# A change to a kernel

A Trainium2 kernel in raw Bass. Each change is traced through the code before it is run; then its result is given, and at the end why.

## The inputs

The reference program's inputs, by name, type and shape:

~~~text
x: float32 [6250, 256]
src: int32 [206250]
dst: int32 [206250]
edge_attr_3: float32 [206250, 3]
L0_gnn_W: float32 [256, 256]
L0_gnn_a_src: float32 [8, 32]
L0_gnn_a_dst: float32 [8, 32]
L0_gnn_edge_W: float32 [256, 3]
L0_gnn_edge_b: float32 [256]
L0_gnn_bias: float32 [256]
L0_mix_Wqkv: float32 [768, 256]
L0_mix_bqkv: float32 [768]
L0_mix_Wproj: float32 [256, 256]
L0_mix_bproj: float32 [256]
L0_mix_temperature: float32 [1, 8, 1, 1]
L0_ffn_Wr: float32 [256, 8]
L0_ffn_br: float32 [8]
L0_ffn_W1: float32 [8, 256, 256]
L0_ffn_b1: float32 [8, 256]
L0_ffn_g1: float32 [8, 256]
L0_ffn_be1: float32 [8, 256]
L0_ffn_m1: float32 [8, 256]
L0_ffn_v1: float32 [8, 256]
L0_ffn_W2: float32 [8, 256, 256]
L0_ffn_b2: float32 [8, 256]
L0_ffn_g2: float32 [8, 256]
L0_ffn_be2: float32 [8, 256]
L0_ffn_m2: float32 [8, 256]
L0_ffn_v2: float32 [8, 256]
L0_ffn_Wo: float32 [8, 256, 256]
L0_ffn_bo: float32 [8, 256]
~~~

## The kernel

This version passes the check below. Parts that the changes do not touch are left out, as marked.

~~~python
import numpy as np
import concourse.bass as bass
import concourse.mybir as mybir
from contextlib import ExitStack
F32 = mybir.dt.float32
BF16 = mybir.dt.bfloat16
I32 = mybir.dt.int32
ALU = mybir.AluOpType
ACT = mybir.ActivationFunctionType
AX = mybir.AxisListType.X
P = 128
C = 256
H = 8
HD = C // H
# ... lines 15 to 32 left out
GE = TG * P
WN = P // 2
KW = 8
# ... lines 36 to 38 left out
def wait(eng, sem, value):
    if not (isinstance(value, int) and value <= 0):
        eng.wait_ge(sem, value)
# ... lines 42 to 45 left out
def before(eng, sem, k, u, inc=1):
# ... lines 47 to 83 left out
def led(eng, n, first, ahead, last):
    def one(i, k, u, more=True):
# ... lines 86 to 117 left out
    def sb(self, name, shape, dt=F32):
        return self.stack.enter_context(self.nc.sbuf_tensor(self.tag + name, shape, dt))
# ... lines 120 to 131 left out
def stage_start(nc, dims, ins, keep, scr):
    NT, N, T, S, NJ, NW = (dims[n] for n in ("NT", "N", "T", "S", "NJ", "NW"))
# ... lines 134 to 139 left out
    KS = 2 * KW
    NX = 7
    XB = NT // NX
    R, RT, RP, LAG, FR = 6, 3, 8, 5, 4
    V, A, PE = nc.vector, nc.scalar, nc.tensor
    x_all, ident = keep["x_all"], keep["ident"]
    with ExitStack() as st:
# ... lines 147 to 190 left out
        chain = s.sb("chain", [NW, 2, 2 * KS])
# ... lines 192 to 242 left out
        turned_ = s.sem("turned")
# ... lines 244 to 265 left out
        with nc.Block() as block:
            @block.sync
            def _(sp):
# ... lines 269 to 282 left out
                for i in range(NT + LAG):
# ... lines 284 to 288 left out
                    if i >= LAG:
                        d = i - LAG
                        sp.wait_ge(part2, d + 1)
                        for b in range(2):
                            sp.dma_start(scr["dst_parts"][2 * d + b].rearrange("c n w -> n c w"), parts[b * WN:(b + 1) * WN, d % RP]).then_inc(d_stored[d % RP], 16)
# ... lines 294 to 307 left out
                for u in range(RP):
                    sp.wait_ge(d_stored[u], 32 * len(range(u, NT, RP)))
# ... lines 310 to 313 left out
            def _(pool):
# ... lines 315 to 323 left out
                def at(b):
                    return bass.IndirectOffsetOnAxis(ap=tcol_i[0:SP, b:b + 1], axis=0)
                def features(b):
                    wait(pool, f_split[2], b - FR + 1)
                    pool.indirect_dma_start(out=feats[0:SP, b % FR, :], out_offset=None, in_=ins["edge_f"], in_offset=at(b)).then_inc(f_in[b % FR], 16)
# ... lines 329 to 332 left out
                for b in range(SB):
                    pool.indirect_dma_start(out=got[0:SP, b, :], out_offset=None, in_=ins["dst_rows"], in_offset=at(b)).then_inc(dst_in, 16)
# ... lines 335 to 337 left out
                pool.dma_start(scr["turns"][:, 0:KS].unsqueeze(0), trow_i.rearrange("p (w k) -> p w k", k=KS)).then_inc(turns_out, 16)
                pool.dma_start(scr["turns"][:, KS:2 * KS].unsqueeze(0), jrow_i.rearrange("p (w k) -> p w k", k=KS)).then_inc(turns_out, 16)
                for b in range(2, FR):
                    features(b)
                for b in range(SB):
                    pool.wait_ge(rel_made, b + 1)
                    pool.indirect_dma_start(out=got[0:SP, b, 0:GE], out_offset=None, in_=ins["src_rows"], in_offset=at(b)).then_inc(src_in, 16)
# ... lines 345 to 349 left out
                pool.dma_start(fl[:], scr["flags"].rearrange("(w k) x -> w k x", k=KS)).then_inc(flags_in, 16)
# ... lines 351 to 353 left out
                pool.dma_start(scr["chain"].rearrange("w a k -> w (a k)"), chain[:].rearrange("w a k -> w (a k)")).then_inc(stored, 16)
# ... lines 355 to 373 left out
            def _(pe):
# ... lines 375 to 398 left out
                def turn_rows(b):
# ... lines 400 to 408 left out
                    last.then_inc(turned_, 1)
# ... lines 410 to 427 left out
            def _(act):
                act.wait_ge(var_made, 1)
                A.activation(t1[:], var[:], ACT.Sqrt).then_inc(std_made, 1)
                def put(i):
                    act.wait_ge(xt_done, i + 1)
                    A.copy(x_all[:, i, :].rearrange("p (c n) -> p c n", c=2), ps_t[i % RT][:]).then_inc(xnT_made, 1)
                def first_part(i):
                    u = i % RP
                    act.wait_ge(hs_made, i + 1)
                    wait(act, d_stored[u], 32 * (i // RP))
                    A.copy(parts[:, u, 0, 0:C].rearrange("p (h d) -> p h d", d=HD), heads[:, i % R, :, 1:VE]).then_inc(part0, 1)
                def second_part(i):
                    act.wait_ge(rest1, i + 1)
                    A.copy(parts[:, i % RP, 1, 0:C], rest[:, i % RP, :]).then_inc(part1, 1)
                def split(b, part):
# ... lines 443 to 447 left out
                    A.copy(f_parts[0:SP, b % 4, part * EF:(part + 1) * EF, :], feats[0:SP, b % FR].rearrange("p (f e) -> p f e", e=GE)).then_inc(f_split[part], 1)
                put(0)
                put(1)
                for i in range(NT + 2):
# ... lines 452 to 454 left out
                    if i < NT:
# ... lines 456 to 458 left out
                        A.copy(hs[:, u, :], ps_h[i % RT][:, 0:SRC_W]).then_inc(hs_made, 1)
# ... lines 460 to 465 left out
                    if 10 <= i < 10 + 2 * SB and i % 2 == 0:
                        b = (i - 10) // 2
                        act.wait_ge(turned_, b + 1)
                        A.activation(edge_rel[:, :, b, :].rearrange("p q t -> p t q"), ps_r[b % 2][:, :, 0:SP], ACT.Copy, scale=-1.0).then_inc(rel_put, 1)
            @block.vector
            def _(dve):
# ... lines 472 to 499 left out
                V.tensor_tensor(f[:], f1[:], keep["iota_p"][0:NJ, :], ALU.add).then_inc(f_made, 1)
# ... lines 501 to 520 left out
                V.scalar_tensor_tensor(out=var[:], in0=var[:], scalar=1.0 / C, in1=t0[:], op0=ALU.mult, op1=ALU.add).then_inc(var_made, 1)
# ... lines 522 to 528 left out
                V.tensor_tensor(b_mix, b_mix, ps_b, ALU.add).then_inc(opened, 1)
# ... lines 530 to 532 left out
                def normalise(i):
                    wait(dve, xt_done, i - R + 1)
                    V.tensor_scalar(xn[:, i % R, :], x_all[:, i, :], keep["rstd"][:, i:i + 1], keep["nmr"][:, i:i + 1],
                                    ALU.mult, ALU.add).then_inc(xn_made, 1)
                def middle(i):
                    u = i % RP
                    dve.wait_ge(part0, i + 1)
                    wait(dve, part2, i - RP + 1)
                    V.tensor_tensor(rest[:, u, :].rearrange("p (h d) -> p h d", d=HD), heads[:, i % R, :, 1:VE],
                                    parts[:, u, 0, 0:C].rearrange("p (h d) -> p h d", d=HD), ALU.subtract).then_inc(rest1, 1)
                def low(i):
                    u = i % RP
                    dve.wait_ge(part1, i + 1)
                    V.tensor_tensor(parts[:, u, :, C:HALF], rest[:, u, :].rearrange("p (c n) -> p c n", c=2),
                                    parts[:, u, 1, 0:C].rearrange("p (c n) -> p c n", c=2), ALU.subtract).then_inc(part2, 1)
# ... lines 548 to 592 left out
                def chains():
# ... lines 594 to 599 left out
                    V.memset(chain[:, :, KS:KS + 1], NEG).then_inc(chain_made, 1)
# ... lines 601 to 605 left out
                def places(b):
                    if b == 0:
                        dve.wait_ge(turns_out, 32)
                    dve.wait_ge(turned_, SB + b + 1)
                    V.tensor_copy(edge_idx[:, :, b, :].rearrange("p q t -> p t q"), ps_r[b % 2][:, :, 0:SP]).then_inc(idx_put, 1)
                def remainder(b, part):
                    dve.wait_ge(f_split[part], b + 1)
                    x = feats[0:SP, b % FR].rearrange("p (f e) -> p f e", e=GE)
                    V.tensor_tensor(x, x, f_parts[0:SP, b % 4, part * EF:(part + 1) * EF, :], ALU.subtract).then_inc(f_left[part], 1)
# ... lines 615 to 655 left out
def stage_kv(nc, dims, ins, keep, scr):
    NT, N = dims["NT"], dims["N"]
    V, A, PE = nc.vector, nc.scalar, nc.tensor
    RF, TD = 4, 2 * TG
    NA = dims["NA"]
    RL, GL = HD + 1 + HD, HD + 1
    HH = H // 2
    with ExitStack() as st:
# ... lines 664 to 668 left out
        fac = s.sb("fac", [P, 2, 2 * H])
# ... lines 670 to 679 left out
        ps_g = [s.ps(f"ps_g{c}", [P, 512]) for c in range(2)]
# ... lines 681 to 694 left out
        fac_made = s.sem("fac_made")
# ... lines 696 to 713 left out
        with nc.Block() as block:
            @block.scalar
            def _(act):
                def put_q(i):
                    act.wait_ge(qt_done, i + 1)
                    A.copy(keep["qT"][:, :, i * P:(i + 1) * P], turned[i % 2]).then_inc(qT_made, 1)
                def squares(i):
# ... lines 721 to 723 left out
                    A.activation(sq[:, u, :], ps_qk[u][:], ACT.Square).then_inc(sq_made, 1)
                def values(i):
# ... lines 726 to 728 left out
                    if i == NT - 1:
                        A.activation(vv[:, u, :], ps_v[u][:, 0:C], ACT.Copy, scale=keep["in_range"][:, 0:1]).then_inc(vv_made, 1)
                    else:
                        A.copy(vv[:, u, :], ps_v[u][:, 0:C]).then_inc(vv_made, 1)
                def roots(i):
# ... lines 734 to 737 left out
                    A.activation(nrm[:, u, H:2 * H], ssq[:, u, H:2 * H], ACT.Sqrt).then_inc(nrm_made, 1)
                def queries(i):
                    u = i % 2
                    act.wait_ge(fac_made, i + 1)
# ... lines 742 to 747 left out
                def put_k(i):
# ... lines 749 to 751 left out
                    A.copy(ps_k[:, u, :].rearrange("p (h d) -> p h d", h=H), kp[:, u, :, KO:KO + HD]).then_inc(k_put, 1)
                def own_squares(i):
                    u = i % 2
                    act.wait_ge(k_made, i + 1)
                    A.activation(kp[:, u, :, DUOS:DUOS + HD], kp[:, u, :, KO:KO + HD], ACT.Square).then_inc(r0_made, 1)
# ... lines 757 to 773 left out
                for c in range(2):
                    A.copy(gsb[:, c, :], ps_g[c][:, 0:DUOS]).then_inc(g_put, 1)
# ... lines 776 to 857 left out
            def _(dve):
# ... lines 859 to 866 left out
                def factors(i):
                    u = i % 2
                    dve.wait_ge(nrm_made, i + 1)
                    wait(dve, q_made, i - 1)
                    V.scalar_tensor_tensor(out=fac[:, u, :], in0=nrm[:, u, :], scalar=NORM_EPS, in1=keep["c_out"][:], op0=ALU.max, op1=ALU.mult).then_inc(f_raw, 1)
                def invert(i):
                    u = i % 2
                    dve.wait_ge(f_raw, i + 1)
                    V.reciprocal(fac[:, u, :], fac[:, u, :]).then_inc(fac_made, 1)
                    if i == NT - 1:
                        dve.wait_ge(fac_made, NT)
                        V.tensor_scalar(fac[:, u, :], fac[:, u, :], keep["in_range"][:, 0:1], None, ALU.mult).then_inc(masked, 1)
                def keys(i):
                    u = i % 2
                    dve.wait_ge(fac_made, i + 1)
# ... lines 882 to 924 left out
                V.tensor_copy(rsb[:], ps_r[:, 0:2 * RL + 2 * GL]).then_inc(r_put, 1)
# ... lines 926 to 929 left out
                def spread(v):
# ... lines 931 to 944 left out
            def _(pool):
                pool.wait_ge(idx_in, 16)
                for q in range(NA):
                    u = q % RF
                    wait(pool, rows_kept[u], 16 * (q // RF))
                    for m in range(TD):
                        at = pre_turn(dims, q) * TD + m
                        wait(pool, summed, (q * TD + m) * NT // (NA * TD) - 1)
                        pool.indirect_dma_start(out=rows[:, u, m, :], out_offset=None, in_=scr["src_table"],
                                                in_offset=bass.IndirectOffsetOnAxis(ap=idx[:, at:at + 1], axis=0)).then_inc(rows_in[u], 16)
# ... lines 955 to 966 left out
def stage_mix(nc, dims, ins, keep, scr):
    NT, N, NP, NA = dims["NT"], dims["N"], dims["NP"], dims["NA"]
# ... lines 969 to 973 left out
    RF, TD, FR = 4, 2 * TG, 3
    HH = H // 2
    V, A, PE = nc.vector, nc.scalar, nc.tensor
    qT = keep["qT"]
    with ExitStack() as st:
# ... lines 979 to 1024 left out
        with nc.Block() as block:
# ... lines 1026 to 1038 left out
            def _(pool):
                pool.wait_ge(idx_in, 16)
                for q in range(NP - NA):
                    u = q % RF
                    wait(pool, rows_kept[u], 16 * (q // RF))
                    for m in range(TD):
                        at = pre_turn(dims, NA + q) * TD + m
                        wait(pool, weighed, (q * TD + m) * 4 * U // ((NP - NA) * TD) - 2)
                        pool.indirect_dma_start(out=rows[:, u, m, :], out_offset=None, in_=scr["src_table"],
                                                in_offset=bass.IndirectOffsetOnAxis(ap=idx[:, at:at + 1], axis=0)).then_inc(rows_in[u], 16)
            @block.tensor
            def _(pe):
# ... lines 1051 to 1079 left out
                for u in range(U + 2):
                    c, n = span(u)
                    due = tiles_due(u)
                    for b in range(4):
# ... lines 1084 to 1093 left out
                        elif u < U:
                            weigh(u, b - 1)
            @block.scalar
            def _(act):
                def own_squares(u):
                    c, n = span(u)
                    wait(act, weighed, 4 * (u - 2) + 1)
                    A.activation(own[:, u % 2, :], qT[:, c, n], ACT.Square).then_inc(own_made, 1)
                own_squares(0)
                for u in range(U + 3):
                    for b in range(4):
                        if u < U:
# ... lines 1106 to 1108 left out
                            for f in range(2):
                                A.activation(feats[0:FB, g % FR, 2 * f:2 * f + 2, :], ps_s[0:FB, 2 * f:2 * f + 2, 0:W], ACT.Square).then_inc(feat_made, 1)
# ... lines 1111 to 1123 left out
            def _(dve):
                def quadratic(u):
# ... lines 1126 to 1128 left out
                    V.scalar_tensor_tensor(out=pq[:], in0=ps_x[:, 0:W], scalar=keep["ls"][:, c:c + 1], in1=qT[:, c, n],
                                           op0=ALU.add, op1=ALU.mult).then_inc(pq_made, 1)
# ... lines 1131 to 1137 left out
                    V.tensor_scalar(den[:], den[:], QK_SCALE ** 4 * N, None, ALU.add).then_inc(den_made, 1)
# ... lines 1139 to 1147 left out
                def divide(u):
# ... lines 1149 to 1152 left out
                    V.scalar_tensor_tensor(out=ynT[:, hb // 2 % 2, c, hb % 2 * W:(hb % 2 + 1) * W], in0=ps_n[u % 2][:, 0:W], scalar=keep["v0"][:, c:c + 1],
                                           in1=rd[:, u % 2, :], op0=ALU.add, op1=ALU.mult).then_inc(yn_made, 1)
                def residual(i):
# ... lines 1156 to 1158 left out
                    V.tensor_tensor(xr[:, sb % 2, t, :], ps_o[:, 0:C], xr[:, sb % 2, t, :], ALU.add).then_inc(res_made, 1)
# ... lines 1160 to 1169 left out
def plan_dims(N, E):
    NT = -(-N // P)
    NJ = 2 * NT
    T = -(-E // GE)
    D = -(-(T + NJ - 1) // 4) * 2
    S = 2 * D + (-2 * D) % (2 * KW)
    assert NT % 2 == 1 and NT % 7 == 0 and E < T * GE and S <= 1024 and S % 8 == 0 and NJ <= P
    return dict(N=N, E=E, NT=NT, NJ=NJ, T=T, S=S, D=D, NW=S // (2 * KW), NP=D * PRE_TURNS // PRE_OF, NA=D * PRE_TURNS // PRE_OF * KV_TURNS // KV_OF)
def pre_before(dims, d):
    return d * dims["NP"] // dims["D"]
def is_pre(dims, d):
    return pre_before(dims, d + 1) > pre_before(dims, d)
def pre_turn(dims, q):
    return -(-(q + 1) * dims["D"] // dims["NP"]) - 1
def lay_out(a):
    a = {n: np.asarray(v) for n, v in a.items()}
    N, E = a["x"].shape[0], a["src"].shape[0]
    d = plan_dims(N, E)
    NT, T = d["NT"], d["T"]
# ... lines 1189 to 1205 left out
    own = np.eye(2 * KW, dtype=np.float32)[turn_]
    o["turn_of"] = np.concatenate([own, own[:, ::-1]], axis=1)
# ... lines 1208 to 1218 left out
    both = eye[i_] + eye[j_]
# ... lines 1220 to 1238 left out
    last = np.full(-(-T // P) * P, 1 << 20, np.int32)
# ... lines 1240 to 1254 left out
def stage_edges(nc, dims, ins, keep, scr):
    D, NW, NJ, T = dims["D"], dims["NW"], dims["NJ"], dims["T"]
    KS = 2 * KW
    TD = 2 * TG
    ED = 2 * GE
    LAG = KW + 3
    R = 15
    RL = 3
    RP = 2
    V, A, PE = nc.vector, nc.scalar, nc.tensor
    sums = keep["sums"]
    with ExitStack() as st:
        s = Kit(nc, st, "s_")
        FR = 3 + 3 * EP
        head_of = s.sb("head_of", [P, H])
        head_row = s.sb("head_row", [H, P])
        turn_of = s.sb("turn_of", [P, 2, KS])
        head_sum = s.sb("head_sum", [P, 60])
        perm = s.sb("perm", [P, P])
        a_dst = s.sb("a_dst", [P, 2])
        p64 = s.sb("p64", [P, 1])
        high = s.sb("high", [P, 1])
        one = s.sb("one", [P, 1])
        ones8 = s.sb("ones8", [H, P])
        w_rows = keep["w_rows"]
        rows = s.sb("rows", [P, R, TD, SRC_W])
# ... lines 1281 to 1287 stand in the diff
        idx_w = s.sb("idx_w", [P, 3, KS * TG], I32)
        rel_w = s.sb("rel_w", [P, 3, KS * TG])
        pen_w = s.sb("pen_w", [P, 2, 3 * GE + 2], BF16)
        chain_w = s.sb("chain_w", [H, 2, 2, 2 * KS])
        a_win = s.sb("a_win", [P, 2, TG, P])
        leak = s.sb("leak", [P, GE])
        sc = s.sb("sc", [P, GE])
        run_f = s.sb("run_f", [P, GE])
        seg = s.sb("seg", [P, GE])
        ends = s.sb("ends", [P, 2, KS])
        runs = s.sb("runs", [H, 2, 2 * KS + 1])
        carry = s.sb("carry", [H, 2 * KS])
        gap = s.sb("gap", [H, 1])
        gain = s.sb("gain", [H, 1])
        gain8 = s.sb("gain8", [H, H])
        picked = s.sb("picked", [P, 2, KS])
        cfb = s.sb("cfb", [P, 2])
        prob = s.sb("prob", [P, GE])
        a_w = s.sb("a_w", [P, KW, TD, H])
        first = s.sb("first", [P, 2, 2])
        fac = s.sb("fac", [P, H])
        ps_d = s.ps("ps_d", [P, 2, ED])
        ps_f = s.ps("ps_f", [P, 2, ED])
# ... lines 1311 to 1313 left out
        ps_p, ps_g = ps_x[:, 0:GE], ps_x[:, GE + 4 * KS:GE + 4 * KS + H]
        ps_end, ps_c = ps_x[0:H, GE:GE + 2 * KS], ps_x[:, GE + 2 * KS:GE + 4 * KS]
# ... lines 1316 to 1323 left out
        table_in = s.sem2("table_in", RL)
        feat_in = s.sem2("feat_in", RP)
        rel_in = s.sem2("rel_in", RP)
# ... lines 1327 to 1331 left out
        hot_made = s.sem("hot_made")
        spread = [s.sem("spread_a"), s.sem("spread_b")]
# ... lines 1334 to 1341 left out
        ends_made = s.sem("ends_made")
        ends_done = s.sem("ends_done")
        chained = s.sem("chained")
        kept = s.sem("kept")
        carry_made = s.sem("carry_made")
        gap_made = s.sem("gap_made")
        gain_made = s.sem("gain_made")
# ... lines 1349 to 1356 left out
        turned_ = s.sem("turned")
        a_made = s.sem("a_made")
        first_hot = s.sem("first_hot")
        first_made = s.sem("first_made")
        fac_made = s.sem("fac_made")
# ... lines 1362 to 1367 left out
        scaled = s.sem("scaled")
        def win(d):
            return d // KW, d % KW
        def rows_due(d):
            return 16 * TD * sum(not is_pre(dims, x) for x in range(d % R, d + 1, R))
        with nc.Block() as block:
            @block.sync
            def _(sp):
                for t, n in ((head_of, "head_of"), (head_row, "head_row"), (head_sum, "head_sum"), (a_dst, "a_dst"), (perm, "perm")):
                    sp.dma_start(t[:], ins[n]).then_inc(c_in, 16)
                sp.dma_start(turn_of[:].rearrange("p a k -> p (a k)"), ins["turn_of"]).then_inc(c_in, 16)
                def load_turns(w):
                    wait(sp, added, KS * (w - 3))
                    sp.dma_start(turns_w[:, w % 4, :], scr["turns"][w:w + 1, :]).then_inc(turns_in[w % 4], 16)
                    wait(sp, awin_made, KW * (w - 2))
                    sp.dma_start(idx_w[:, w % 3, :], scr["edge_idx"][:, w * KS * TG:(w + 1) * KS * TG]).then_inc(idx_in[w % 3], 16)
                def load_window(w):
                    wait(sp, hote_made, KW * (w - 2))
                    sp.dma_start(rel_w[:, w % 3, :], scr["edge_rel"][:, w * KS * TG:(w + 1) * KS * TG]).then_inc(relw_in[w % 3], 16)
                    wait(sp, tops_made, w - 1)
                    for b in range(4):
                        v = scr["pen_rows"][KS * w:KS * (w + 1), :].rearrange("(k s) e -> s k e", s=2)[b % 2]
                        sp.dma_start(pen_w[32 * b:32 * (b + 1), w % 2, :], v.unsqueeze(1).to_broadcast([KW, 4, 3 * GE + 2])).then_inc(pen_in[w % 2], 16)
                    wait(sp, carry_made, w - 1)
# ... lines 1392 to 1398 stand in the diff
                def load(d):
                    w, k = win(d)
                    u = d % RL
                    if k == 0:
                        sp.wait_ge(turns_in[w % 4], 16 * (w // 4 + 1))
                    for sub in range(2):
                        i = KS + 2 * k + sub
                        j = sp.value_load(turns_w[0:1, w % 4, i:i + 1], min_val=0, max_val=NJ - 1)
                        if sub == 0:
                            wait(sp, spread[1], d - RL + 1)
                        sp.dma_start(table[:, u, sub, :], row(scr["dst_parts"], j).rearrange("o c n w -> (o c n) w")).then_inc(table_in[u], 16)
# ... lines 1410 to 1415 left out
                for d in range(D):
                    w, k = win(d)
# ... lines 1418 to 1422 left out
                    if k == 1 and w + 1 < NW:
                        load_turns(w + 1)
            @block.gpsimd
            def _(pool):
                for d in range(D):
                    w, k = win(d)
# ... lines 1429 to 1434 left out
                    for m in range(TD):
                        pool.indirect_dma_start(out=rows[:, d % R, m, :], out_offset=None, in_=scr["src_table"],
                                                in_offset=bass.IndirectOffsetOnAxis(ap=idx_w[:, w % 3, k * TD + m:k * TD + m + 1], axis=0)).then_inc(rows_in[d % R], 16)
            @block.tensor
            def _(pe):
                pe.wait_ge(set_up, 1)
                pe.wait_ge(c_in, 16 * 6)
                def encode(d):
                    pe.wait_ge(feat_in[d // 2 % RP], 16 * (d // 2 // RP + 1))
                    wait(pe, enc_made, d)
                    for c in range(2):
# ... lines 1446 to 1464 stand in the diff
                    if k == 0:
                        wait(pe, sc_made, w)
                    for c in range(2):
                        pe.wait_ge(prod_made[c], d + 1)
                    for c in range(2):
                        for sub in range(2):
                            b = 2 * c + sub
                            last = PE.matmul(ps_s[32 * b:32 * (b + 1), :], head_sum[:, 28 - 4 * k:60 - 4 * k], enc[:, d % 2, c, sub * GE:(sub + 1) * GE],
                                             start=(k == 0), stop=False, skip_group_check=True)
                    last.then_inc(reduced, 1)
                def add_src(w):
                    pe.wait_ge(awin_made, min(D, KW * (w + 1)))
                    for t in range(TG):
                        last = PE.matmul(ps_s[:, t * P:(t + 1) * P], a_win[:, w % 2, t, :], keep["ident"][:], start=False, stop=True, skip_group_check=True)
                    last.then_inc(x_done, 1)
                def aggregate(d):
                    w, k = win(d)
                    if k > 0:
                        j = pe.value_load(turns_w[0:1, w % 4, KS + 2 * k:KS + 2 * k + 1], min_val=0, max_val=NJ - 1)
# ... lines 1484 to 1487 left out
                    if k > 0:
                        PE.matmul(ps_a[:, 0, 0:SRC_W], keep["ident"][:], sums[:, bass.ds(j, 1), :].rearrange("p o w -> p (o w)"),
                                  start=True, stop=False, skip_group_check=True)
                    for sub in range(2):
                        for t in range(TG):
                            last = PE.matmul(ps_a[t * WN:(t + 1) * WN, sub, 0:SRC_W], hot_e[:, d % 3, 2 * sub + t, :], rows[:, d % R, 2 * sub + t, :],
                                             start=(sub == 1 or k == 0), stop=True, skip_group_check=True)
                        last.then_inc(summed[sub], 1)
                encode(0)
                for tau in range(D + LAG + 1):
                    w, k = win(tau)
                    if tau < D:
                        spread_out(tau)
                    if k == 0 and w > 0:
                        if w <= NW:
                            add_src(w - 1)
                    if tau + 1 < D:
                        encode(tau + 1)
                    if k == 1 and 0 < w <= NW:
                        pe.wait_ge(ends_made, w)
                        wait(pe, weighed, tau - LAG)
                        wait(pe, a_made, w - 1)
                        wait(pe, fac_made, w - 2)
                        PE.matmul(ps_end, head_of[:], ends[:].rearrange("p a k -> p (a k)"), start=True, stop=True).then_inc(ends_done, 1)
                    if k == 2 and 0 < w <= NW:
                        pe.wait_ge(carry_made, w)
                        wait(pe, weighed, tau - LAG)
                        PE.matmul(ps_c, head_row[:], carry[:], start=True, stop=True).then_inc(carry_done, 1)
                    if tau >= LAG + 1:
                        aggregate(tau - LAG - 1)
                    if k == 3 and 0 < w <= NW:
                        pe.wait_ge(prob_made, w)
                        wait(pe, weighed, KW * (w - 1))
                        for t in range(TG):
                            PE.matmul(ps_p.rearrange("p (k s t x) -> p t k s x", s=2, t=TG, x=H)[:, t], prob[:, t * P:(t + 1) * P], perm[:],
                                      start=True, stop=True, skip_group_check=True)
                        pe.wait_ge(gain8_made, w)
                        PE.matmul(ps_g, ones8[:], gain8[:], start=True, stop=True).then_inc(turned_, 1)
                    if tau < D:
                        reduce(tau)
            @block.scalar
            def _(act):
                def rectify(d):
                    act.wait_ge(enc_done, d + 1)
                    wait(act, reduced, d - 1)
                    A.activation(enc[:, d % 2], ps_f[:], ACT.Relu).then_inc(enc_made, 1)
                def take_src(d):
                    w, k = win(d)
                    if is_pre(dims, d):
                        q = pre_before(dims, d)
                        act.wait_ge(kept_in[q % RQ], 16 * (q // RQ + 1))
                    else:
                        act.wait_ge(rows_in[d % R], rows_due(d))
                    if k == 0:
                        wait(act, x_done, w - 1)
                    A.copy(a_win[:, w % 2].rearrange("p t (c s k h) -> p s t c k h", c=2, s=2, k=KW)[:, :, :, :, k, :].rearrange("p s t c h -> p s t c h"),
                           rows[:, d % R].rearrange("p (s t) (c h e) -> p s t c h e", s=2, c=2, e=VE)[:, :, :, :, :, 0]).then_inc(awin_made, 1)
                def leaked(w):
# ... lines 1546 to 1554 stand in the diff
                    act.wait_ge(gain_made, w + 1)
                    A.activation(gain8[:], keep["ident"][0:H, 0:H], ACT.Copy, scale=gain[:, 0:1]).then_inc(gain8_made, 1)
                def by_edge(w):
                    act.wait_ge(turned_, w + 1)
                    wait(act, exps_put, KW * w)
                    A.copy(a_w[:].rearrange("p k m h -> p (k m h)"), ps_p).then_inc(a_made, 1)
                def put_exps(d):
                    w, k = win(d)
                    act.wait_ge(a_made, w + 1)
                    act.wait_ge(awin_made, d + 1)
                    A.copy(rows[:, d % R].rearrange("p t (h e) -> p t h e", e=VE)[:, :, :, 0], a_w[:, k]).then_inc(exps_put, 1)
                def one_hot(d):
                    w, k = win(d)
# ... lines 1568 to 1570 left out
                    for m in range(TD):
                        A.activation(hot_e[:, d % 3, m, :], keep["iota_row"][:, 0:WN], ACT.Abs, bias=rel_w[:, w % 3, k * TD + m:k * TD + m + 1]).then_inc(dist_made, 1)
                    act.wait_ge(dist_made, TD * (d + 1))
                    A.activation(hot_e[:, d % 3], hot_e[:, d % 3], ACT.Relu, scale=-1.0, bias=one[:, 0:1]).then_inc(hote_made, 1)
                def put_back(d):
                    w, k = win(d)
                    j = act.value_load(turns_w[0:1, w % 4, KS + 2 * k:KS + 2 * k + 1], min_val=0, max_val=NJ - 1)
                    act.wait_ge(summed[0], d + 1)
                    A.copy(sums[:, bass.ds(j, 1), :].rearrange("p o w -> p (o w)"), ps_a[:, 0, 0:SRC_W]).then_inc(added, 1)
                rectify(0)
                for tau in range(D + LAG + 1):
# ... lines 1582 to 1587 stand in the diff
                        rectify(tau + 1)
                    d = tau - LAG - 1
                    if 0 <= d and win(d)[1] > 0:
                        put_back(d)
# ... lines 1592 to 1598 stand in the diff
                        one_hot(tau - LAG + 1)
            @block.vector
            def _(dve):
                V.memset(feat[0:3], 1.0).then_inc(cleared, 1)
                V.memset(ones8[:], 1.0)
                V.memset(one[:], 1.0)
                V.memset(runs[:], NEG)
                V.tensor_scalar(high[:], keep["iota_p"][:], float(WN), float(WN), ALU.is_ge, ALU.mult).then_inc(cleared, 1)
                dve.wait_ge(cleared, 2)
# ... lines 1608 to 1623 stand in the diff
                        dve.wait_ge(spread[c], d + 1)
                        V.scalar_tensor_tensor(out=enc[:, d % 2, c, :], in0=enc[:, d % 2, c, :], scalar=a_dst[:, c:c + 1], in1=ps_d[:, c, :],
                                               op0=ALU.add, op1=ALU.mult).then_inc(prod_made[c], 1)
                def scores(w):
                    dve.wait_ge(leak_made, w + 1)
                    wait(dve, prob_made, w)
                    V.tensor_tensor(sc[:], ps_s[:], leak[:], ALU.max).then_inc(sc_made, 1)
                def forwards(w):
                    dve.wait_ge(pen_in[w % 2], 64 * (w // 2 + 1))
                    dve.wait_ge(sc_made, w + 1)
                    V.tensor_tensor_scan(run_f[:], pen_w[:, w % 2, 0:GE], sc[:], NEG, ALU.add, ALU.max).then_inc(run_made, 1)
                def back(w):
                    dve.wait_ge(run_made, w + 1)
# ... lines 1637 to 1645 stand in the diff
                    dve.wait_ge(chain_in[u], 16 * (w // 2 + 1))
                    wait(dve, kept, w)
                    V.tensor_tensor_scan(runs[:, u, 1:2 * KS + 1], chain_w[:, u, 0, :], ps_end, runs[:, u, 0:1], ALU.add, ALU.max).then_inc(chained, 1)
# ... lines 1649 to 1659 stand in the diff
                def pick_sum(w):
                    dve.wait_ge(picked_made, w + 1)
                    V.reduce_sum(cfb[:], picked[:], AX).then_inc(cfb_made, 1)
                def lead(w):
                    dve.wait_ge(cfb_made, w + 1)
                    V.scalar_tensor_tensor(out=seg[:], in0=pen_w[:, w % 2, GE + 1:2 * GE + 1], scalar=cfb[:, 0:1], in1=seg[:], op0=ALU.add, op1=ALU.max).then_inc(led_made, 1)
                def shift(w):
                    dve.wait_ge(led_made, w + 1)
                    V.scalar_tensor_tensor(out=seg[:], in0=pen_w[:, w % 2, 2 * GE + 1:3 * GE + 1], scalar=cfb[:, 1:2], in1=seg[:], op0=ALU.add, op1=ALU.max).then_inc(tops_made, 1)
# ... lines 1669 to 1676 stand in the diff
                    V.tensor_tensor(y, y, fac[:].unsqueeze(2).to_broadcast([P, H, VE]), ALU.mult).then_inc(scaled, 1)
                def add(d, sub):
                    w, k = win(d)
                    i = KS + 2 * k + sub
                    j = dve.value_load(turns_w[0:1, w % 4, i:i + 1], min_val=0, max_val=NJ - 1)
                    if sub == 0 and k == 0 and w > 0:
                        rescale(w, j)
                        dve.wait_ge(scaled, w)
                    dve.wait_ge(summed[sub], d + 1)
                    wait(dve, added, 2 * d + sub)
                    y = sums[:, bass.ds(j, 1), :].rearrange("p o w -> p (o w)")
                    V.tensor_tensor(y, ps_a[:, sub, 0:SRC_W], y, ALU.add).then_inc(added, 1)
                def weigh(d):
                    w, k = win(d)
                    dve.wait_ge(a_made, w + 1)
                    v = rows[:, d % R].rearrange("p t (h e) -> p t h e", e=VE)[:, :, :, 1:VE]
# ... lines 1693 to 1698 stand in the diff
                    if tau < D:
# ... lines 1700 to 1707 stand in the diff
                        dve.wait_ge(cleared, 2 + LAG)
                    chain = k if 0 < w <= NW else KW
                    if chain == 1:
                        chain_runs(w - 1)
                    elif chain == 2:
                        pick(w - 1)
                    if tau >= LAG + 1 and win(tau - LAG - 1)[1] == 0:
                        add(tau - LAG - 1, 0)
                    if chain == 0:
                        forwards(w - 1)
                    elif chain == 1:
                        carry_on(w - 1)
                    elif chain == 2:
                        pick_sum(w - 1)
                    if 0 <= tau - LAG < D and chain != 3:
# ... lines 1723 to 1730 stand in the diff
                        add(tau - LAG - 1, 1)
                    if chain == 0:
                        both_ends(w - 1)
                    elif chain == 2:
                        shift(w - 1)
                    elif chain == 3:
                        weigh(tau - LAG)
        s.free()
def stage_combine(nc, dims, ins, keep, scr):
    NT = dims["NT"]
    SB = 7
    NG = NT // SB
    R = 3
    LATE = 2 * SB + R + 2
    V, A, PE = nc.vector, nc.scalar, nc.tensor
    sums, norm = keep["sums"], keep["norm"]
    x1, gate, xT = keep["y_all"], keep["gate"], keep["xT"]
    with ExitStack() as st:
# ... lines 1749 to 1796 left out
        with nc.Block() as block:
# ... lines 1798 to 1815 left out
            def _(dve):
# ... lines 1817 to 1836 left out
                def residual(i):
# ... lines 1838 to 1841 left out
                    V.tensor_tensor(x1[:, i, :], agg[:, i % 2, :], x1[:, i, :], ALU.add).then_inc(x1_made, 1)
# ... lines 1843 to 1845 left out
                def add_means(g):
                    b = batch(g)
                    dve.wait_ge(stats_made, SB * (g + 1))
                    V.tensor_tensor(apart[:, b], stats[:, b, 1], stats[:, b, 4], ALU.subtract).then_inc(apart_made, 1)
                    V.tensor_tensor(total[:, b], stats[:, b, 1], stats[:, b, 4], ALU.add).then_inc(total_made, 1)
                def within(g):
                    b = batch(g)
                    V.scalar_tensor_tensor(out=var[:, b], in0=stats[:, b, 2], scalar=C * LN_EPS, in1=stats[:, b, 5], op0=ALU.add, op1=ALU.add).then_inc(within_made, 1)
# ... lines 1854 to 1857 left out
                def variance(g):
# ... lines 1859 to 1861 left out
                    V.scalar_tensor_tensor(out=var[:, b], in0=var[:, b], scalar=1.0 / C, in1=apart[:, b], op0=ALU.mult, op1=ALU.add).then_inc(var_made, 1)
# ... lines 1863 to 1866 left out
                def offset(g):
# ... lines 1868 to 1871 left out
                for i in range(NT + 2):
# ... lines 1873 to 1877 left out
                    if g >= 0:
                        if j == 0:
                            add_means(g)
                        elif j == 1:
                            within(g)
                        elif j == 2:
                            variance(g)
                        elif j == 4:
# ... lines 1886 to 1888 left out
                    elif i == NT:
                        residual(NT - 1)
                    if g >= 0:
                        if j == 1:
                            between(g)
                        elif j == 5:
                            offset(g)
# ... lines 1896 to 1901 left out
                offset(g)
                dve.wait_ge(norm_in, 160)
                for q in "12":
                    V.tensor_scalar(norm["v" + q][:], norm["v" + q][:], BN_EPS, None, ALU.add).then_inc(veps_made, 1)
                for q in "12":
                    link(V.tensor_tensor(norm["b" + q][:], norm["b" + q][:], norm["m" + q][:], ALU.subtract))
                for m, q in enumerate("12"):
# ... lines 1909 to 1912 left out
                    link(V.tensor_tensor(norm["b" + q][:], norm["b" + q][:], norm["be" + q][:], ALU.add))
# ... lines 1914 to 1918 left out
                V.tensor_tensor(lg, lg, top[:].unsqueeze(2).to_broadcast([P, NT, EXPERTS]), ALU.subtract).then_inc(shifted, 1)
# ... lines 1920 to 1924 left out
            def _(act):
                def normalise(i):
                    A.activation(xT[:, :, i * P:(i + 1) * P], x1[:, i, :].rearrange("p (c n) -> p c n", c=2), ACT.Identity, scale=rstd[:, i:i + 1], bias=nmr[:, i:i + 1]).then_inc(xn_made, 1)
                def put(i):
                    act.wait_ge(turned_x, i + 1)
                    A.copy(xT[:, :, i * P:(i + 1) * P], ps_t[i % 2][:]).then_inc(xT_made, 1)
                def root(g):
                    act.wait_ge(var_made, g + 1)
                    A.activation(var[:, batch(g)], var[:, batch(g)], ACT.Sqrt).then_inc(std_made, 1)
# ... lines 1934 to 1942 left out
                for m, q in enumerate("12"):
                    act.wait_ge(veps_made, m + 1)
                    A.activation(norm["v" + q][:], norm["v" + q][:], ACT.Sqrt).then_inc(vstd_made, 1)
                act.wait_ge(shifted, 1)
                A.activation(lg, lg, ACT.Exp).then_inc(exps, 1)
# ... lines 1948 to 1974 left out
def stage_experts(nc, dims, ins, keep, scr, out):
# ... lines 1976 to 1979 left out
    with ExitStack() as st:
        s = Kit(nc, st, "e_")
        w = {n: keep["weights"][:, m] for m, n in enumerate(("W1", "W2", "Wo"))}
        scale, shift = {n: keep["norm"]["g" + n] for n in "12"}, {n: keep["norm"]["b" + n] for n in "12"}
# ... lines 1984 to 1994 left out
        with nc.Block() as block:
            @block.sync
            def _(sp):
                def body(i):
                    sp.wait_ge(o_added[3], EXPERTS * (i + 1))
                    sp.dma_start(out[:, bass.ds(i * SB, SB), :], keep["y_all"][:, bass.ds(i * SB, SB), :]).then_inc(out_stored, 16)
# ... lines 2001 to 2003 left out
            def _(dve):
                V = nc.vector
                def body(i):
                    for e in range(EXPERTS):
                        turn = i * EXPERTS + e
                        for b in range(SB):
# ... lines 2010 to 2012 left out
                            V.scalar_tensor_tensor(out=y, in0=keep["bo"][:, e, :], scalar=keep["gate"][:, bass.ds(i * SB + b, 1), e:e + 1].rearrange("p o e -> p (o e)"),
                                                   in1=y, op0=ALU.mult, op1=ALU.add).then_inc(b_added[q], 1)
                        for b in range(SB):
# ... lines 2016 to 2020 left out
                            V.scalar_tensor_tensor(out=y, in0=ps_o[q][:, r, :], scalar=keep["gate"][:, bass.ds(i * SB + b, 1), e:e + 1].rearrange("p o e -> p (o e)"),
                                                   in1=y, op0=ALU.mult, op1=ALU.add).then_inc(o_added[q], 1)
                turns(dve, NS, body)
            @block.scalar
            def _(act):
                def body(i):
                    for e in range(EXPERTS):
                        turn = i * EXPERTS + e
                        for q in range(4):
# ... lines 2030 to 2032 left out
                            nc.scalar.activation(h1[:, m, hf * W:(hf + 1) * W], ps[q][:, 0:W], ACT.Relu,
                                                 scale=scale["1"][:, e, m:m + 1], bias=shift["1"][:, e, m:m + 1]).then_inc(h1_made[q], 1)
                        for q in range(4):
# ... lines 2036 to 2038 left out
                            nc.scalar.activation(h2[:, m, hf * W:(hf + 1) * W], ps[q][:, 0:W], ACT.Relu,
                                                 scale=scale["2"][:, e, m:m + 1], bias=shift["2"][:, e, m:m + 1]).then_inc(h2_made[q], 1)
# ... lines 2041 to 2077 left out
def build(nc, dims, ins, out):
    NT, S = dims["NT"], dims["S"]
    def dram(name, shape, dt=F32):
        return nc.dram_tensor("scratch_" + name, shape, dt, kind="Internal").ap()
    NJ, NW, KS = dims["NJ"], dims["NW"], 2 * KW
# ... lines 2083 to 2134 left out
~~~

## The check

Each version is built for the chip and then run in the instruction-level simulator with its race detector on. The run must end, and the outputs must be finite and agree with the reference within bounds. A version can fail by a data race, a semaphore race, a deadlock, NaN or inf, wrong values, a read of memory that it has not written, or a refusal by the build. The simulator fills memory that was never written with NaN and refuses most reads of bytes that still belong to an earlier tile. The race detector takes semaphore waits and drains, with what follows from them, as order. Queue order serves between TensorE's matmuls and transposes, except in the row-tile case below; on another engine it does not order a compute instruction's write after an earlier compute instruction's read, whatever the distance. It also counts as data races, when nothing orders them, two engines on one PSUM bank and 32-partition quadrant, reads included; two matmuls from different row tiles of one tiling mode into one bank and quadrant; and two Pool instructions in which different Q7 cores both read or both write the same 16 partitions, the cores being counted from each operand's start partition. A wait on an engine's compute instruction covers its earlier compute instructions. Most reads of SBUF or PSUM bytes last written under another tensor's name are refused, padding included.

## Change 1, to the kernel above

~~~diff
--- before.py
+++ after.py
@@ -1281,7 +1281,7 @@
         table = s.sb("table", [P, RL, 2, HALF], BF16)
         feat = s.sb("feat", [FR, RP, 2, ED], BF16)
         relb = s.sb("relb", [P, RP, 2, ED], BF16)
-        hot = s.sb("hot", [P, 2, ED], BF16)
+        hot = s.sb("hot", [P, 2, 2, ED], BF16)
         enc = s.sb("enc", [P, 2, 2, ED])
         hot_e = s.sb("hot_e", [P, 3, TD, WN])
         turns_w = s.sb("turns_w", [1, 4, 2 * KS], I32)
@@ -1392,7 +1392,7 @@
                     sp.dma_start(chain_w[:, w % 2].rearrange("p a k -> p (a k)"), scr["chain"][w].rearrange("a k -> (a k)").partition_broadcast(H)).then_inc(chain_in[w % 2], 16)
                 def load_pair(g):
                     u = g % RP
-                    wait(sp, hot_made, 2 * (g - RP + 1))
+                    wait(sp, hot_made, g - RP + 1)
                     sp.dma_start(relb[:, u].rearrange("p a e -> p (a e)"), scr["rel_rows"][4 * g:4 * g + 4].rearrange("s e -> (s e)").partition_broadcast(P)).then_inc(rel_in[u], 16)
                     wait(sp, enc_done, 2 * (g - RP + 1))
                     sp.dma_start(feat[3:FR, u].rearrange("f a e -> f (a e)"), scr["step_parts"][g].unsqueeze(0).to_broadcast([3, EP, 4 * GE])).then_inc(feat_in[u], 16)
@@ -1446,19 +1446,19 @@
                         last = PE.matmul(ps_f[:, c, :], w_rows[:, c * P:(c + 1) * P], feat[:, d // 2 % RP, d % 2, :], start=True, stop=True)
                     last.then_inc(enc_done, 1)
                 def spread_out(d):
-                    u, v = d % RL, d % 2
-                    pe.wait_ge(hot_made, d + 1)
+                    u, v, x = d % RL, d // 2 % 2, d % 2
+                    pe.wait_ge(hot_made, d // 2 + 1)
                     pe.wait_ge(table_in[u], 32 * (d // RL + 1))
                     for c in range(2):
                         wait(pe, prod_made[c], d)
                     for sub in range(2):
                         for c in range(2):
                             PE.matmul(ps_d[:, c, sub * GE:(sub + 1) * GE], table[c * 64:(c + 1) * 64, u, sub, C:HALF],
-                                      hot[c * 64:(c + 1) * 64, v, sub * GE:(sub + 1) * GE], start=(sub == 0), stop=False, skip_group_check=True)
+                                      hot[c * 64:(c + 1) * 64, v, x, sub * GE:(sub + 1) * GE], start=(sub == 0), stop=False, skip_group_check=True)
                     for c in range(2):
                         for sub in range(2):
                             last = PE.matmul(ps_d[:, c, sub * GE:(sub + 1) * GE], table[:, u, sub, c * P:(c + 1) * P],
-                                             hot[:, v, sub * GE:(sub + 1) * GE], start=False, stop=True, skip_group_check=True)
+                                             hot[:, v, x, sub * GE:(sub + 1) * GE], start=False, stop=True, skip_group_check=True)
                         last.then_inc(spread[c], 1)
                 def reduce(d):
                     w, k = win(d)
@@ -1546,9 +1546,28 @@
                     act.wait_ge(x_done, w + 1)
                     wait(act, sc_made, w)
                     A.activation(leak[:], ps_s[:], ACT.Copy, scale=SLOPE).then_inc(leak_made, 1)
+                def starts(w):
+                    act.wait_ge(hot_made, KW // 2 * w + 1)
+                    wait(act, fac_made, w - 2)
+                    h = hot[:, KW // 2 * w % 2, 0, 0:1]
+                    A.copy(first[:, w % 2, 0:1], h)
+                    A.activation(first[:, w % 2, 1:2], h, ACT.Identity, scale=-1.0, bias=one[:, 0:1]).then_inc(first_made, 1)
+                def keep_run(w):
+                    u = w % 2
+                    act.wait_ge(chained, w + 1)
+                    A.copy(runs[:, 1 - u, 0:1], runs[:, u, KS:KS + 1]).then_inc(kept, 1)
+                def fall(w):
+                    act.wait_ge(carry_made, w + 1)
+                    wait(act, gain_made, w)
+                    A.activation(gap[:], carry[:, 0:1], ACT.Relu, scale=-1.0, bias=runs[:, w % 2, 2 * KS:2 * KS + 1]).then_inc(gap_made, 1)
+                def factors(w):
+                    act.wait_ge(turned_, w + 1)
+                    act.wait_ge(first_made, w + 1)
+                    wait(act, scaled, w - 1)
+                    A.activation(fac[:], ps_g, ACT.Identity, scale=first[:, w % 2, 0:1], bias=first[:, w % 2, 1:2]).then_inc(fac_made, 1)
                 def exponents(w):
                     act.wait_ge(gap_made, w + 1)
-                    A.activation(gain[:], gap[:], ACT.Exp).then_inc(gain_made, 1)
+                    A.activation(gain[:], gap[:], ACT.Exp, scale=-1.0).then_inc(gain_made, 1)
                     act.wait_ge(shifted, w + 1)
                     wait(act, turned_, w)
                     A.activation(prob[:], sc[:], ACT.Exp).then_inc(prob_made, 1)
@@ -1582,6 +1601,9 @@
                     w, k = win(tau)
                     if k == 0 and 0 < w <= NW:
                         leaked(w - 1)
+                    if k == 2 and 0 < w <= NW:
+                        keep_run(w - 1)
+                        fall(w - 1)
                     if k == 3 and 0 < w <= NW:
                         exponents(w - 1)
                     if tau + 1 < D:
@@ -1592,7 +1614,11 @@
                     if tau < D:
                         take_src(tau)
                     if k == 3 and 0 < w <= NW:
+                        if w > 1:
+                            factors(w - 1)
                         by_edge(w - 1)
+                    if k == 1 and tau < D:
+                        starts(w)
                     if 0 <= tau - LAG < D:
                         put_exps(tau - LAG)
                     if 0 <= tau - LAG + 1 < D:
@@ -1608,16 +1634,12 @@
                 V.tensor_tensor(p64[:], keep["iota_p"][:], high[:], ALU.subtract).then_inc(set_up, 1)
                 dve.wait_ge(c_in, 16 * 6)
                 dve.wait_ge(set_up, 1)
-                def spreader(d):
-                    w, k = win(d)
-                    dve.wait_ge(rel_in[d // 2 % RP], 16 * (d // 2 // RP + 1))
-                    wait(dve, spread[1], d - 1)
-                    V.tensor_scalar(hot[:, d % 2, :], relb[:, d // 2 % RP, d % 2, :], p64[:, 0:1], None, ALU.is_equal).then_inc(hot_made, 1)
-                    if k == 0:
-                        dve.wait_ge(hot_made, d + 1)
-                        V.tensor_copy(first[:, w % 2, 0:1], hot[:, d % 2, 0:1]).then_inc(first_hot, 1)
-                        dve.wait_ge(first_hot, w + 1)
-                        V.tensor_scalar(first[:, w % 2, 1:2], first[:, w % 2, 0:1], -1.0, 1.0, ALU.mult, ALU.add).then_inc(first_made, 1)
+                def spreader(g):
+                    dve.wait_ge(rel_in[g % RP], 16 * (g // RP + 1))
+                    wait(dve, spread[1], 2 * (g - 1))
+                    if g >= 2 and (g - 2) % (KW // 2) == 0:
+                        dve.wait_ge(first_made, (g - 2) // (KW // 2) + 1)
+                    V.tensor_scalar(hot[:, g % 2], relb[:, g % RP], p64[:, 0:1], None, ALU.is_equal).then_inc(hot_made, 1)
                 def multiply(d):
                     dve.wait_ge(enc_made, d + 1)
                     for c in range(2):
@@ -1637,9 +1659,9 @@
                     V.tensor_tensor_scan(backwards(seg[:], 0, GE), backwards(pen_w[:, w % 2, :], 1, GE + 1), backwards(run_f[:], 0, GE), NEG, ALU.add, ALU.max).then_inc(seg_made, 1)
                 def both_ends(w):
                     dve.wait_ge(seg_made, w + 1)
-                    for a, at in ((0, GE - 1), (1, 0)):
-                        last = V.tensor_scalar(ends[:, a, :], turn_of[:, a, :], seg[:, at:at + 1], None, ALU.mult)
-                    last.then_inc(ends_made, 1)
+                    v = seg[:]
+                    at = bass.AP(v.tensor, v.offset + GE - 1, [v.ap[0], [1 - GE, 2], [0, KS]])
+                    V.tensor_tensor(ends[:], turn_of[:], at, ALU.mult).then_inc(ends_made, 1)
                 def chain_runs(w):
                     u = w % 2
                     dve.wait_ge(ends_done, w + 1)
@@ -1649,11 +1671,8 @@
                 def carry_on(w):
                     u = w % 2
                     dve.wait_ge(chained, w + 1)
+                    wait(dve, gap_made, w)
                     V.tensor_tensor(carry[:], runs[:, u, 0:2 * KS], chain_w[:, u, 1, :], ALU.add).then_inc(carry_made, 1)
-                    V.tensor_copy(runs[:, 1 - u, 0:1], runs[:, u, KS:KS + 1]).then_inc(kept, 1)
-                def fall(w):
-                    dve.wait_ge(carry_made, w + 1)
-                    V.tensor_scalar(gap[:], carry[:, 0:1], runs[:, w % 2, 2 * KS:2 * KS + 1], 0.0, ALU.subtract, ALU.min).then_inc(gap_made, 1)
                 def pick(w):
                     dve.wait_ge(carry_done, w + 1)
                     V.tensor_tensor(picked[:].rearrange("p a k -> p (a k)"), ps_c, turn_of[:].rearrange("p a k -> p (a k)"), ALU.mult).then_inc(picked_made, 1)
@@ -1669,8 +1688,6 @@
                     dve.wait_ge(tops_made, w + 1)
                     V.tensor_tensor(sc[:], sc[:], seg[:], ALU.subtract).then_inc(shifted, 1)
                 def rescale(w, j):
-                    dve.wait_ge(a_made, w + 1)
-                    V.tensor_scalar(fac[:], ps_g, first[:, w % 2, 0:1], first[:, w % 2, 1:2], ALU.mult, ALU.add).then_inc(fac_made, 1)
                     dve.wait_ge(fac_made, w)
                     dve.wait_ge(added, KS * w)
                     y = sums[:, bass.ds(j, 1), :].rearrange("p o (h e) -> p (o h) e", e=VE)
@@ -1693,6 +1710,7 @@
                     by = ps_p[:, k * TD * H:(k + 1) * TD * H].rearrange("p (m h) -> p m h", h=H)
                     V.tensor_tensor(v, v, by.unsqueeze(3).to_broadcast([P, TD, H, HD]), ALU.mult).then_inc(weighed, 1)
                 spreader(0)
+                spreader(1)
                 NZ = -(-NJ // LAG)
                 for tau in range(D + LAG + 1):
                     w, k = win(tau)
@@ -1700,8 +1718,8 @@
                         multiply(tau)
                     if k == 0 and 0 < w <= NW:
                         scores(w - 1)
-                    if tau + 1 < D:
-                        spreader(tau + 1)
+                    if tau % 2 == 1 and tau + 3 < D:
+                        spreader((tau + 3) // 2)
                     if tau < LAG:
                         V.memset(sums[:, tau * NZ:min(NJ, (tau + 1) * NZ), :], 0.0).then_inc(cleared, 1)
                     if tau == LAG:
@@ -1723,8 +1741,6 @@
                         weigh(tau - LAG)
                     if chain == 0:
                         back(w - 1)
-                    elif chain == 1:
-                        fall(w - 1)
                     elif chain == 2:
                         lead(w - 1)
                     if tau >= LAG + 1:
~~~

### Trace

1. Hunks in order.
- `hot` grows to [P, 2, 2, ED] bf16: slot by pair, then step in pair.
- `load_pair`: the `hot_made` wait now counts pairs.
- `spread_out`: waits `hot_made >= d//2+1`, reads `hot[:, d//2 % 2, d % 2]`.
- ScalarE gains `starts`, `keep_run`, `fall`, `factors`; `exponents` gets `scale=-1.0`. Touched: `hot`, `one`, `first`, `runs`, `gap`, `carry`, `fac`, `ps_g`.
- ScalarE loop: `keep_run` and `fall` at k==2, `factors` at k==3 for w>1, `starts` at k==1.
- `spreader(g)` writes a whole pair; the `first` writes leave VectorE.
- `both_ends`: one `tensor_tensor` with a hand-built pattern on `seg`.
- `carry_on` gains a `gap_made` wait and loses the `runs` copy; VectorE `fall` is removed.
- `rescale` loses the `a_made` wait and the `fac` write.
- VectorE loop: `spreader(0)`, `spreader(1)`, then `spreader((tau+3)//2)` at odd tau.

2. `hot` against TensorE. KW=8, LAG=11, RP=2. `spreader(g)` overwrites slot g%2, last read by `spread_out(2g-4)` and `spread_out(2g-3)`. It waits `spread[1] >= 2(g-1)`; for g=2 that is 2, the last matmul of `spread_out(1)`. The Trainium skill page "TensorE: Matmul & The Clock Gate" states that matmuls complete in program order, so all reads are covered. D is a multiple of 8; the last odd tau with tau+3<D is D-5, giving g=D/2-1, the last pair. `spread_out(D-1)` needs `hot_made >= D/2`, which is the total. `spread_out(4)` needs pair 2, issued at VectorE tau 1 after `multiply(1)`. No cycle.

3. `relb`. `load_pair(2)` waits `hot_made >= 1`, meaning `spreader(0)` has read slot 0. `spreader(1)` up front needs `load_pair(1)`, whose waits are ≤0; the call sites are left out. `spreader(g)` at VectorE tau 2g-3 needs the `relb` load, which precedes the `enc_done` wait inside `load_pair`.

4. `starts(w)` reads `hot[:, 4w % 2 = 0, 0, 0:1]` after `hot_made >= 4w+1`: pair 4w, step 8w, the old element. The next writer of slot 0 is `spreader(4w+2)`, which waits `first_made >= w+1`; that covers both ScalarE reads. `starts(w)` sits at ScalarE tau 8w+1, the spreader at VectorE tau 8w+1. Earlier ScalarE work there, `rectify(8w+2)`, needs `encode(8w+2)` and `reduce(8w)`, so `multiply(8w+1)`, issued before the spreader. `put_back(8w-11)` needs an aggregate from TensorE tau 8w+1, after `ends_made >= w` from VectorE tau 8w. All reachable.

5. `first` and `fac`. `factors(x)` runs for x=1..NW-1, so `fac_made` equals x after it; `rescale(w)` waits `fac_made >= w`, matching the old count. `starts(w)` overwrites the slot read by `factors(w-2)` and waits `fac_made >= w-2`; that one was issued at tau 8w-5. `factors(x)` waits `scaled >= x-1`, the last reader of `fac`; `rescale(x-1)` is at VectorE tau 8x+4, well before 8x+11. `rescale(x)` at tau 8x+12 follows.

6. `runs`, `carry`, `gap`. `keep_run(w)` writes `runs[:, 1-u, 0:1]` after `chained >= w+1`. Its earlier readers are `chain_runs(w-1)` and `carry_on(w-1)`, both before `chain_runs(w)` on VectorE, and a wait covers the earlier ones. `chain_runs(w)` waits `kept >= w`; it overwrites columns 1..32 of slot u, read by `keep_run(w-2)` and `fall(w-2)`, both before `keep_run(w-1)` on ScalarE. `fall(w)` reads column 32 of slot w%2 after `carry_made >= w+1`, which follows `chained`. `carry_on(w)` waits `gap_made >= w`. `fall(w)` waits `gain_made >= w` before overwriting `gap`. The `NEG` memset precedes on VectorE. Value: relu(runs − carry) = −min(carry − runs, 0), and `Exp` with scale −1 restores the old gain; finiteness is as before unless NEG is infinite, which affected the old subtraction equally.

7. `both_ends`. Pattern [[row,P],[1-GE,2],[0,KS]] from offset GE-1: a=0 reads column GE-1, a=1 column 0, as before. Shape [P,2,16] matches `ends`. Dim 0 is the partition step, the later step stays inside the row and fits 16 bits; all operands start at partition 0.

8. PSUM. `ps_p`, `ps_end`, `ps_c`, `ps_g` are all slices of `ps_x`. `ps_p` holds KW·TD·H = 128·TG = GE columns; `ps_d` [P,2,ED] with c per bank and ED=2·GE ≤ 512 gives GE=256. `ps_x` then spans 256+64+8=328 fp32, one bank; its allocation is left out, but `wait(pe, weighed, tau - LAG)` before the `ps_end` write fits a shared bank. The new reader is ScalarE `factors(x)` at tau 8x+11. Can another engine touch the bank then?

9. VectorE against `factors(x)`. `weigh(d)` reads `ps_p` after `a_made >= w+1`. `factors(x)` is issued before `by_edge(x)`, so `a_made >= x+1` covers it for window x. Window x-1 weighs: TensorE waits `weighed >= 8x` before the `ps_p` write, and `factors` waits `turned_ >= x+1`. `chain_runs(x)` and `pick(x)` precede `shifted`, `prob_made`, `turned_`. `chain_runs(x+1)` and `pick(x+1)` come after `weigh(8x)` on VectorE, which waited `a_made`. Closed by the placement before `by_edge`.

10. TensorE against `factors(x)`. The `ps_end` write at loop w waits `a_made >= w-1`, that is `by_edge(w-2)`, covering `factors(w-2)`; `factors(w-1)` waits `turned_ >= w`, later. `fac_made >= w-2` agrees. The `ps_c` and `ps_g` writes follow that in TensorE order after the same wait. `put_exps` waits `a_made` independently.

11. Removed waits. `rescale` lost `a_made >= w+1`. It now touches only `sums` and `fac`, and `weigh(8w)` at tau 8w+11 already waited the same value earlier on VectorE. `first_hot` is unused and never incremented or waited.

12. Does `carry` race with TensorE? `carry_on(w)` overwrites `carry` read by the `ps_c` matmul of w-1; `pick(w-1)` waited `carry_done >= w` earlier on VectorE. Deadlock check at k==2: ScalarE tau 8w+2 waits `chained` and `carry_made` from VectorE tau 8w+1, whose spreader needs `starts(w)` (tau 8w+1, earlier) and whose `chain_runs(w-1)` needs `kept >= w-1` from the previous window. `starts` is behind `put_exps`? No: it precedes it in tau 8w+1; the earlier `put_exps(8w-11)` needs `a_made >= w-1`, long done. At ScalarE tau 8w+3, `factors(w-1)` follows `take_src` and `put_back(8w-9)`, as `by_edge` did.

13. Operand legality. `A.copy` bf16 to fp32 in SBUF; `Identity` with `one` as bias, written by `V.memset(one)` before `spreader(0)`, covered by `hot_made`. The two ScalarE writes in `starts` hit different columns. `fall` uses 8 partitions for input, bias and output. `factors` has pointer scale and bias with a PSUM input, the form used in `stage_experts`. `hot` adds 2 KiB per partition; the SBUF total cannot be formed from the printed lines.

14. Weighing. No unordered pair and no cycle came out of the printed lines. The riskiest new access is the ScalarE read of `ps_g` in the shared bank, closed by issuing `factors` before `by_edge` and by the `a_made` waits in `weigh` and before the `ps_end` matmul. Residual risk lies in the left-out `load_pair` call sites, SBUF space and the hand-built pattern. The version is expected to pass.

Verdict before the run: it passes the check (chance of passing: 77 in 100).

### Result

The version passed the check. It also gave the right result on a Trainium2 chip.

## Why change 1 passed

A near version failed with a data race:

~~~text
PsumBankConflict: PSUM bank conflict (core 0): DVE READ(s_ps_x) and the earlier Activation READ(s_ps_x) both use PSUM bank 7, partitions 0-31, and nothing orders them: the earlier instruction is Activation instruction #1352 and engine DVE is only synchronized with Activation instructions through #1351.
Prior Instruction I-52733 : ACT Activation wait:S[s_first_made]>=2 out=[dt.float32@s_fac_set:[[8, 128], [1, 8]]] in=[dt.float32@s_ps_x_set+320:[[512, 128], [1, 8]], dt.float32@s_first_set+3:[[4, 128], [1, 1]], dt.float32@s_first_set+2:[[4, 128], [1, 1]], 0] func=ActivationFunctionType.Identity  update:S[s_fac_made]++1
[cut]
~~~

From that version to this one:

~~~diff
--- before.py
+++ after.py
@@ -1615,7 +1615,7 @@
                         take_src(tau)
                     if k == 3 and 0 < w <= NW:
-                        by_edge(w - 1)
                         if w > 1:
                             factors(w - 1)
+                        by_edge(w - 1)
                     if k == 1 and tau < D:
                         starts(w)
~~~

The riskiest new access is the ScalarE read of `ps_g` in `factors`. `ps_g` starts at column `GE + 4 * KS` of `ps_x`; the message prints `s_ps_x_set+320`, so GE is 256 (256 + 64), and `ps_p` lies in the same bank 7. The rule stands in the check and in the Trainium skill page "PSUM — Partial Sum Buffer": two engines on one bank and quadrant collide, reads against reads and disjoint columns included.

VectorE reads `ps_p` in `weigh` after `dve.wait_ge(a_made, w + 1)`, which `by_edge` increments. This version issues `factors(w - 1)` before `by_edge(w - 1)`, and a wait on an engine's compute instruction covers its earlier compute instructions, so `a_made` also covers the `ps_g` read.

The near version swaps the two calls. I-52733 waits `s_first_made>=2` and increments `s_fac_made`: it is `factors(1)`, the first such call, Activation #1352. VectorE is synchronized only through #1351, likely `by_edge(1)`. The VectorE read is not named; it is likely `weigh(8)` at tau 19, which waits `a_made >= 2`. Before the change the `ps_g` read ran on VectorE itself, behind the `a_made` wait in `rescale`. The near version on a chip: not run.

The trace in hindsight. Steps 8 and 9 decided it: shared bank, closed by `factors` before `by_edge`.

Step 2, "D is a multiple of 8", is false: `plan_dims` makes D a multiple of 2, and S is what is padded to 16. Evenness still gives tau D-5 and pair D/2-1.

Step 4, "so `multiply(8w+1)`", is false: `reduce(8w)` and `spread_out(8w+1)` wait `prod_made >= 8w+1`, which is `multiply(8w)`.

Step 8 inferred GE=256 and one bank with the allocation left out; offset 320 and bank 7 confirm both. Step 3 rested on left-out `load_pair` call sites. The pass settles those, the SBUF space and the hand-built `seg` pattern; the chip run also gave the right result.

To carry over. When a PSUM read moves to another engine, list every slice that shares its bank, and check that semaphore waits or drains, with what follows from them, order the other engines' later accesses behind it: for example, that the semaphore the other engines wait on, directly or through another engine, is incremented by that read or by a later compute instruction or drain of the same engine.
